# A change to a kernel

A Trainium2 kernel in raw Bass. Each change is traced through the code before it is run; then its result is given, and at the end why.

## The kernel

This version passes the check below. Parts that the changes do not touch are left out, as marked.

~~~python
from contextlib import ExitStack
import concourse.bass as bass
from concourse import mybir
F32 = mybir.dt.float32
F32R = mybir.dt.float32r
BF16 = mybir.dt.bfloat16
I32 = mybir.dt.int32
ALU = mybir.AluOpType
ACT = mybir.ActivationFunctionType
AX = mybir.AxisListType
EPS = 1e-5
NOWHERE = float(2 ** 20)
GROUP = 4
LEAD = 15
TILE = 128
def attention_and_experts(nc, x, ctx_in, wq_t, wq, wk_t, wk, wv_t, wv, wo, g2_rows, columns, b2_columns,
# ... lines 17 to 19 left out
    B, T, D = x.shape
# ... lines 21 to 26 left out
    E = lb_rows.shape[1]
    UNITS = down_t.shape[1]
    SHARED = UNITS - E
    BLOCK = GROUP * T
    NB = B // GROUP
    TURNS = NB - 5
    R = B * T
    NT = tile_ids.shape[1]
# ... lines 35 to 45 left out
    with top:
# ... lines 47 to 57 left out
        BEFORE = sb("before", [128, E, E])
# ... lines 59 to 72 left out
        with one:
# ... lines 74 to 213 left out
            def need(eng, s, n, r, top_value, per=GROUP, apart=False):
                if isinstance(r, int):
                    n = min(n, top_value)
                    if n > 0:
                        eng.wait_ge(s, n)
                elif apart:
                    assert n > 0
                    eng.wait_ge(s, n + per * r)
                    eng.sem_inc(passed, 1)
                else:
                    assert n > 0
                    eng.wait_ge(s, n + per * r)
            def valid(b):
                return 0 <= b < B
            def steps(eng, step):
                for i in range(-5, LEAD):
                    step(i, 0)
                with eng.Fori(0, TURNS) as r:
# ... lines 232 to 238 left out
            def _(sp):
# ... lines 240 to 282 left out
                for j in range(GROUP):
                    sp.wait_ge(send_full[j], 16 * NB)
            @block.gpsimd
            def _(pool):
# ... lines 287 to 301 left out
                def rank(s, r):
                    def then(k):
                        need(pool, ranking, 5 * s + k, r, 10 ** 6, 5)
                    need(pool, compared, 2 * s + 2, r, 2 * NB, 2)
# ... lines 306 to 323 left out
                def step(i, r):
# ... lines 325 to 347 left out
                    for first, js in ((14, (0, 1)), (15, (2,)), (16, (3,))):
                        s = (i - first) // 4
                        if i % 4 == first % 4 and 0 <= s < NB - 1:
                            for j in js:
                                need(pool, slot_ready, 4 * (s + 1), r, 4 * NB, 4, apart=True)
                                need(pool, send_full[j], 16 * (s + 1), r, 16 * NB, 16, apart=True)
# ... lines 354 to 356 left out
            def _(dve):
# ... lines 358 to 420 left out
                def score(s, r):
                    need(dve, negexp_ready, s + 2, r, NB + 1, 1)
                    nc.vector.tensor_scalar(EX1[:, :, :], EX[:, :, :], 1.0, None, ALU.add).then_inc(denominator, 1)
                    need(dve, denominator, s + 1, r, NB, 1)
                    need(dve, ranked, s + 1, r, NB + 1, 1)
                    nc.vector.reciprocal(SC[:, :, :], EX1[:, :, :]).then_inc(scored, 1)
                    need(dve, scored, s + 1, r, NB, 1)
# ... lines 428 to 432 left out
                def route(s, r):
                    def then(k):
                        need(dve, routing, RC * s + k, r, 10 ** 6, RC)
                    need(dve, ranked, s + 2, r, NB + 1, 1)
                    need(dve, off_done, s + 1, r, NB + 1, 1)
# ... lines 438 to 454 left out
                def step(i, r):
                    if i % 2 == 0 and valid(i - 8):
                        p = (i - 8) // 2
                        need(dve, lg_done, p + 1, r, B // 2, 2)
                        need(dve, negexp_ready, p // 2 + 1, r, NB + 1, 1)
# ... lines 460 to 496 left out
                    if i % 4 == 1 and 13 <= i < 13 + B:
                        s = (i - 13) // 4
                        need(dve, off_done, s + 2, r, NB + 1, 1)
                        need(dve, off_ready, s + 1, r, NB + 1, 1)
# ... lines 501 to 505 left out
                        need(dve, rows_ready, s + 1, r, NB, 1)
# ... lines 507 to 511 left out
                        need(dve, slot_ready, 4 * s, r, 4 * NB, 4)
# ... lines 513 to 526 left out
            def _(act):
                def step(i, r):
                    j = i % 4
                    if i % 2 == 0 and valid(i + 2):
# ... lines 531 to 533 left out
                        nc.scalar.activation(X1T[:, :, :].rearrange("p a b -> p (a b)"), tr_ps[:, 0:4 * T], ACT.Copy)\
                            .then_inc(x1t_ready, 1)
                    if valid(i + 2):
                        need(act, x2t_done, i + 3, r, B)
                        need(act, s_done, i + 1, r, B)
                        nc.scalar.activation(X2T[:, i % 2, :, :], x2t_ps[0:FH, :, 0:K], ACT.Copy)\
# ... lines 540 to 547 left out
                    if valid(i - 4):
# ... lines 549 to 551 left out
                        nc.scalar.activation(XNT[:, :, bass.ds(b * T + r * BLOCK, T)],
                                             tr_ps[:, 0:2 * T].rearrange("p (a b) -> p a b", b=T), ACT.Copy)\
                            .then_inc(xnt_ready, 1)
                        nc.scalar.activation(XNS[:, :, (b % 4) * T:(b % 4 + 1) * T],
                                             tr_ps[:, 0:2 * T].rearrange("p (a b) -> p a b", b=T), ACT.Copy)\
# ... lines 557 to 564 left out
                    if i % 4 == 2 and 10 <= i < 10 + B:
                        s = (i - 10) // 4
                        need(act, lg_ready, 2 * s + 2, r, B // 2, 2)
                        nc.scalar.activation(EX[:, :, :], LG[:, :, :], ACT.Exp, scale=-1.0).then_inc(negexp_ready, 1)
                    if valid(i + 4):
# ... lines 570 to 572 left out
                        nc.scalar.activation(N1[:, b % 4, :], X[:, b + GROUP * r, :], ACT.Identity,
                                             bias=NM[0:T, j, 4:5], scale=RS[0:T, j, 4:5]).then_inc(n1_ready, 1)
                    if valid(i - 3):
# ... lines 576 to 579 left out
                        nc.scalar.activation(XN[:, b % 2, :], X[:, b + GROUP * r, :], ACT.Identity,
                                             bias=NM[0:T, j, 3:4], scale=RS[0:T, j, 3:4]).then_inc(xn_ready, 1)
                    if isinstance(r, int) and 0 <= i < CHUNKS:
                        act.wait_ge(stage_full[i % 2], 16 * (i // 2 + 1))
                        n = CHUNK // 128
                        nc.scalar.activation(GUH[:, i * n:(i + 1) * n, :],
                                             STG[:, i % 2, :].rearrange("p (a b) -> p a b", b=128), ACT.Copy)\
                            .then_inc(whi_ready, 1)
                    if valid(i - 1):
# ... lines 589 to 591 left out
                        nc.scalar.activation(CT[:, b % 2, :, :].rearrange("p a b -> p (a b)"), ct_ps[0:FH, 0:2 * T],
                                             ACT.Copy).then_inc(ct_ready, 1)
# ... lines 594 to 597 left out
            def _(pe):
# ... lines 599 to 627 left out
                def step(i, r):
# ... lines 629 to 655 left out
                    if i % 2 == 0 and valid(i + 2):
# ... lines 657 to 660 left out
                        need(pe, off_ready, (i - 10) // 4 + 1, r, NB + 1, 1)
# ... lines 662 to 704 left out
                    if i % 2 == 1 and valid(i - 7):
# ... lines 706 to 709 left out
                        need(pe, off_ready, (i - 10) // 4 + 1, r, NB + 1, 1)
# ... lines 711 to 717 left out
                    if i % 4 == 1 and 13 <= i < 13 + B:
# ... lines 719 to 721 left out
                        need(pe, off_ready, s + 1, r, NB, 1)
# ... lines 723 to 730 left out
        with two:
            def s2(name, shape, dt=F32):
                return sb(name, shape, dt, two)
            PAIRS = NT // 2
# ... lines 735 to 737 left out
            WDH = s2("down_hi", [128, UNITS, D], F32R)
            WDL = s2("down_lo", [128, UNITS, D], F32R)
            WD = s2("down", [128, UNITS, D])
            XSH = s2("xn_hi", [128, 2, DT, BLOCK], F32R)
            XSL = s2("xn_lo", [128, 2, DT, BLOCK], F32R)
            SG = s2("silu", [128, 2, BLOCK])
            HF = s2("hidden", [128, 2, BLOCK])
# ... lines 745 to 748 left out
            TH = s2("tile_hidden", [TILE, 2, 2, TILE])
            THH = s2("tile_hidden_t_hi", [128, 2, 2 * TILE], F32R)
            THL = s2("tile_hidden_t_lo", [128, 2, 2 * TILE], F32R)
            YR = s2("returned", [128, 2, 2, GROUP, D])
            TOT = s2("totals", [128, 2, E])
            CNT = s2("counts", [128, E])
            INV = s2("counts_inv", [128, E])
            WM = s2("mean_weight", [128, E])
            EI = s2("expert_ids_sb", [128, E])
            TI = s2("tile_ids_sb", [128, NT])
            TS = s2("tile_starts_sb", [128, NK])
            HAS = s2("has_tile", [128, E, NK])
            TC = s2("tile_counts", [128, E])
            TCB = s2("tile_counts_before", [128, E, E])
            TF = s2("tile_first", [128, E])
            TE = s2("tile_end", [128, E])
            FL = s2("full_start", [128, E])
            TX = s2("tile_expert", [128, NT])
            TROW = s2("tile_row", [128, NT], I32)
            PK = s2("pair_units", [128, PAIRS])
            TABF = s2("tile_table_f", [128, PAIRS + 3])
            TAB = s2("tile_table", [128, PAIRS + 3], I32)
            ROWI = s2("row_ids_sb", [128, 1])
            OVER = s2("tile_overlap", [128, NT])
            ROWF = s2("tile_row_f", [128, NT])
            SKIP = s2("tile_skip", [128, NT])
            MINE = s2("tile_row_ids", [128, NT])
            SECOND = s2("is_second", [128, 2, 2])
            DESTF = s2("row_to_f", [128, 2, 2])
            DEST = s2("row_to", [128, 4, 2], I32)
            PAST = s2("past_expert", [128, NT, E])
            flat = YR[:, :, :, :, :].rearrange("p n w a d -> p (n w a d)")
            at_yo, at_sg = 8 * SW, 8 * SW + 4 * D
# ... lines 782 to 789 stand in the diff
            consts_full = sem("consts_full")
            tot_done = sem("tot_done")
            tot_ready = sem("tot_ready")
            mean_chain = sem("mean_chain")
            mean_ready = sem("mean_ready")
            plan = sem("plan")
            table_ready = sem("table_ready")
            dhi_ready = sem("dhi_ready")
            dlo_ready = sem("dlo_ready")
            xhi_ready = sem("xhi_ready")
            xlo_ready = sem("xlo_ready")
            g_done = sem("g_done")
            u_done = sem("u_done")
            silu_ready = sem("silu_ready")
            h_ready = sem("h_ready")
            hhi_ready = sem("hhi_ready")
            hlo_ready = sem("hlo_ready")
            d_done = sem("d_done")
            fin_ready = sem("fin_ready")
            tile_full = [sem(f"tile_full{j}") for j in range(4)]
            tt_done = sem("tile_t_done")
            tthi_ready = sem("tile_t_hi_ready")
            ttlo_ready = sem("tile_t_lo_ready")
            tg_done = sem("tile_gate_up_done")
            tsilu_ready = sem("tile_silu_ready")
            th_ready = sem("tile_hidden_ready")
            tht_done = sem("tile_hidden_t_done")
            thhi_ready = sem("tile_hidden_hi_ready")
            thlo_ready = sem("tile_hidden_lo_ready")
            ty_done = sem("tile_out_done")
            ty_ready = sem("tile_out_ready")
            ty_sent = [sem(f"tile_out_sent{j}") for j in range(2)]
            second_ready = sem("second_ready")
            destf_ready = sem("destf_ready")
            dest_ready = sem("dest_ready")
            returned = [sem(f"returned{j}") for j in range(2)]
            adding = sem("adding_returned")
            added = sem("added_returned")
            stored = sem("stored")
            passed2 = sem("passed_a_wait2")
            def need(eng, s, n, r, per, apart=False):
                if isinstance(r, int):
                    if n > 0:
                        eng.wait_ge(s, n)
                else:
                    assert n > 0
                    eng.wait_ge(s, n + per * r)
                    if apart:
                        eng.sem_inc(passed2, 1)
            def tiles(eng, step):
                first = 6
                turns = (PAIRS - 2 - first) // 4
                for i in range(first):
                    step(i, 0)
                with eng.Fori(0, turns) as r:
                    for i in range(first, first + 4):
                        step(i, r)
                for i in range(first + 4 * turns, PAIRS + DEPTH):
# ... lines 848 to 860 stand in the diff
                sp.dma_start(WD[:, :, :], down_t).then_inc(down_full, 16)
                for dst, src in ((EI, expert_ids), (TI, tile_ids), (TS, tile_starts), (ROWI, row_ids)):
                    sp.dma_start(dst[:, :], src).then_inc(consts_full, 16)
                for j in range(GROUP):
                    sp.wait_ge(sent[j], 32 * NB)
                sp.wait_ge(table_ready, 1)
                def load(p, r):
                    need(sp, tt_done, p - 3, r, 4, apart=True)
                    need(sp, destf_ready, p - 3, r, 4, apart=True)
                    for k in range(2):
                        row = sp.value_load(TROW[0:1, bass.ds(2 * p + k + 8 * r, 1)], min_val=0,
                                            max_val=E * R - TILE)
                        sp.dma_start(XT[:, p % 4, k, :], token_rows[bass.ds(row, TILE), :])\
                            .then_inc(tile_full[p % 4], 16)
                def step(i, r):
                    if pair(i + 2):
                        load(i + 2, r)
                load(0, 0)
                load(1, 0)
                tiles(sp, step)
                for j in range(2):
                    sp.wait_ge(ty_sent[j], 32 * PAIRS // 2)
                back = expert_rows.rearrange("(w b t) d -> t w b d", w=2, t=T)
                def fetch(n, r):
                    need(sp, added, 2 * (n - 1), r, 4)
                    for w in range(2):
                        sp.dma_start(YR[0:T, n % 2, w, :, :], back[:, w, bass.ds(GROUP * n + 2 * GROUP * r, GROUP), :])\
                            .then_inc(returned[n % 2], 16)
                def store(n, r):
                    need(sp, added, 2 * (n + 1), r, 4, apart=True)
                    rows = bass.ds(GROUP * n + 2 * GROUP * r, GROUP)
                    sp.dma_start(out_rows[:, rows, :], X[:, rows, :]).then_inc(stored, 16)
                fetch(0, 0)
                fetch(1, 0)
                with sp.Fori(0, (NB - 2) // 2) as r:
# ... lines 896 to 898 left out
                store(NB - 2, 0)
                store(NB - 1, 0)
                sp.wait_ge(stored, 16 * NB)
            @block2.gpsimd
            def _(pool):
                pool.wait_ge(slot_ready, 4 * NB)
                for j in range(GROUP):
                    pool.wait_ge(send_full[j], 16 * NB)
                    send(j)
                def step(i, r):
                    if pair(i - 4):
# ... lines 910 to 912 left out
                        for k in range(2):
                            nc.gpsimd.indirect_dma_start(
                                expert_rows, bass.IndirectOffsetOnAxis(ap=DEST[:, p % 4, k:k + 1], axis=0),
                                YO[:, p % 2, k, :], None, bounds_check=2 * R - 1, oob_is_err=False)\
# ... lines 917 to 919 left out
            def _(act):
                def halves(n, r):
                    need(act, g_done, 2 * (n - 1), r, 4)
                    need(act, u_done, 2 * (n - 1), r, 4)
                    nc.scalar.activation(XSH[:, n % 2, :, :], XNT[:, :, bass.ds(n * BLOCK + 2 * BLOCK * r, BLOCK)],
                                         ACT.Copy).then_inc(xhi_ready, 1)
                def unit(n, u, r):
                    q = SHARED * n + u
                    need(act, g_done, q + 1, r, 4)
                    need(act, h_ready, q - 1, r, 4)
                    nc.scalar.activation(SG[:, u, :], g_ps[:, u, 0:BLOCK], ACT.Silu).then_inc(silu_ready, 1)
                    need(act, h_ready, q + 1, r, 4)
                    need(act, d_done, q - 1, r, 4)
                    nc.scalar.activation(HH[:, u, :], HF[:, u, :], ACT.Copy).then_inc(hhi_ready, 1)
                def block_step(n, r):
                    unit(n, 0, r)
                    if n < NB - 1:
                        halves(n + 1, r)
                    unit(n, 1, r)
                def step(i, r):
                    if pair(i):
                        need(act, tt_done, i + 1, r, 4)
                        need(act, tg_done, i - 1, r, 4)
                        nc.scalar.activation(XTH[:, i % 2, :], d_ps[:, i % 2, :], ACT.Copy).then_inc(tthi_ready, 1)
                    if pair(i - 2):
                        p = i - 2
                        need(act, tht_done, p + 1, r, 4)
                        need(act, ty_done, p - 1, r, 4)
                        nc.scalar.activation(THH[:, p % 2, :], d_ps[:, 2 + p % 2, 0:2 * TILE], ACT.Copy)\
                            .then_inc(thhi_ready, 1)
                    if pair(i - 1):
                        p = i - 1
                        need(act, tg_done, p + 1, r, 4)
                        need(act, th_ready, p - 1, r, 4)
                        nc.scalar.activation(TSG[:, p % 2, :, :],
                                             g_ps[:, p % 2, :].rearrange("p (k g n) -> p k g n", k=2, g=2)[:, :, 0, :],
                                             ACT.Silu).then_inc(tsilu_ready, 1)
                    if pair(i - 3):
                        p = i - 3
                        need(act, ty_done, p + 1, r, 4)
                        need(act, ty_sent[p % 2], 32 * (p // 2), r, 64)
                        nc.scalar.activation(YO[:, p % 2, :, :].rearrange("p k d -> p (k d)"), u_ps[:, p % 2, :],
                                             ACT.Copy).then_inc(ty_ready, 1)
                halves(0, 0)
# ... lines 964 to 978 stand in the diff
                    need(dve, xhi_ready, n + 1, r, 2)
                    nc.vector.tensor_tensor(XSL[:, n % 2, :, :], XNT[:, :, bass.ds(n * BLOCK + 2 * BLOCK * r, BLOCK)],
                                            XSH[:, n % 2, :, :].bitcast(F32), ALU.subtract).then_inc(xlo_ready, 1)
                def unit(n, u, r):
                    q = SHARED * n + u
                    need(dve, u_done, q + 1, r, 4)
                    need(dve, silu_ready, q + 1, r, 4)
                    need(dve, hlo_ready, q - 1, r, 4)
                    need(dve, hhi_ready, q - 1, r, 4)
                    nc.vector.tensor_tensor(HF[:, u, :], u_ps[:, u, 0:BLOCK], SG[:, u, :], ALU.mult)\
                        .then_inc(h_ready, 1)
                    need(dve, hhi_ready, q + 1, r, 4)
                    need(dve, d_done, q - 1, r, 4)
                    nc.vector.tensor_tensor(HL[:, u, :], HF[:, u, :], HH[:, u, :].bitcast(F32), ALU.subtract)\
                        .then_inc(hlo_ready, 1)
                def finish(n, r):
                    need(dve, d_done, SHARED * (n + 1), r, 4)
                    for j in range(GROUP):
                        row = GROUP * n + j + 2 * GROUP * r
                        nc.vector.tensor_tensor(X[:, row, :], d_ps[0:T, j, 0:D], X[:, row, :], ALU.add)\
                            .then_inc(fin_ready, 1)
                def add_returned(n, w, r):
                    rows = bass.ds(GROUP * n + 2 * GROUP * r, GROUP)
                    need(dve, fin_ready, GROUP * (n + 1), r, 2 * GROUP)
                    need(dve, added, 2 * n + w, r, 4)
# ... lines 1004 to 1018 stand in the diff
                        need(dve, tg_done, i - 1, r, 4)
                        nc.vector.tensor_tensor(XTL[:, i % 2, :], d_ps[:, i % 2, :], XTH[:, i % 2, :].bitcast(F32),
                                                ALU.subtract).then_inc(ttlo_ready, 1)
                    if pair(i - 2):
                        p = i - 2
                        need(dve, thhi_ready, p + 1, r, 4)
                        need(dve, ty_done, p - 1, r, 4)
                        nc.vector.tensor_tensor(THL[:, p % 2, :], d_ps[:, 2 + p % 2, 0:2 * TILE],
                                                THH[:, p % 2, :].bitcast(F32), ALU.subtract).then_inc(thlo_ready, 1)
                    if pair(i - 1):
                        p = i - 1
                        need(dve, tsilu_ready, p + 1, r, 4)
                        need(dve, tht_done, p - 1, r, 4)
                        nc.vector.tensor_tensor(TH[:, p % 2, :, :],
                                                g_ps[:, p % 2, :].rearrange("p (k g n) -> p k g n", k=2, g=2)[:, :, 1, :],
                                                TSG[:, p % 2, :, :], ALU.mult).then_inc(th_ready, 1)
                    if pair(i):
                        at = bass.ds(2 * i + 8 * r, 2)
                        need(dve, tile_full[i % 4], 32 * (i // 4 + 1), r, 32)
                        need(dve, destf_ready, i - 1, r, 4)
                        nc.vector.tensor_tensor(SECOND[:, i % 2, :], XT[:, i % 4, :, D + 1], MINE[:, at], ALU.is_gt)\
                            .then_inc(second_ready, 1)
                    if pair(i - 1):
                        p = i - 1
                        need(dve, second_ready, p + 1, r, 4)
                        need(dve, dest_ready, p - 1, r, 4)
                        nc.vector.scalar_tensor_tensor(out=DESTF[:, p % 2, :], in0=SECOND[:, p % 2, :],
                                                       scalar=float(R), in1=XT[:, p % 4, :, D], op0=ALU.mult,
                                                       op1=ALU.add).then_inc(destf_ready, 1)
                    if pair(i - 2):
                        p = i - 2
                        need(dve, destf_ready, p + 1, r, 4)
                        need(dve, ty_sent[p % 2], 32 * (p // 2 - 1), r, 64)
                        nc.vector.tensor_tensor(DEST[:, p % 4, :], DESTF[:, p % 2, :],
                                                SKIP[:, bass.ds(2 * p + 8 * r, 2)], ALU.add).then_inc(dest_ready, 1)
                halves(0, 0)
                dve.wait_ge(tot_done, 1)
                nc.vector.tensor_reduce(TOT[:, :, :], d_ps[:, 0, :].rearrange("p (w b e) -> p w e b", w=2, e=E),
                                        AX.X, ALU.add).then_inc(tot_ready, 1)
                dve.wait_ge(tot_ready, 1)
                nc.vector.tensor_scalar(CNT[:, :], TOT[:, 1, :], 1.0, None, ALU.max).then_inc(mean_chain, 1)
                dve.wait_ge(mean_chain, 1)
                nc.vector.reciprocal(INV[:, :], CNT[:, :]).then_inc(mean_chain, 1)
                dve.wait_ge(mean_chain, 2)
                nc.vector.tensor_tensor(WM[:, :], TOT[:, 0, :], INV[:, :], ALU.mult).then_inc(mean_ready, 1)
                for u in range(SHARED):
# ... lines 1065 to 1072 stand in the diff
                tile = TI[:, :].unsqueeze(2).broadcast_to([128, NT, E])
                dve.wait_ge(consts_full, 64)
                nc.vector.tensor_tensor(HAS[:, :, :], count.unsqueeze(2).broadcast_to([128, E, NK]),
                                        TS[:, :].unsqueeze(1).broadcast_to([128, E, NK]), ALU.is_gt).then_inc(plan, 1)
                nc.vector.tensor_scalar(FL[:, :], count, -float(TILE), None, ALU.add).then_inc(plan, 1)
                dve.wait_ge(plan, 2)
                nc.vector.tensor_reduce(TC[:, :], HAS[:, :, :], AX.X, ALU.add).then_inc(plan, 1)
                dve.wait_ge(plan, 3)
                nc.vector.tensor_tensor(TCB[:, :, :], BEFORE[:, :, :], TC[:, :].unsqueeze(1).broadcast_to([128, E, E]),
                                        ALU.mult).then_inc(plan, 1)
                dve.wait_ge(plan, 4)
                nc.vector.tensor_reduce(TF[:, :], TCB[:, :, :], AX.X, ALU.add).then_inc(plan, 1)
                dve.wait_ge(plan, 5)
                nc.vector.tensor_tensor(TE[:, :], TF[:, :], TC[:, :], ALU.add).then_inc(plan, 1)
                nc.vector.tensor_tensor(A1[:, :, :], tile, over_tiles(TF[:, :]), ALU.subtract).then_inc(plan, 1)
                dve.wait_ge(plan, 7)
# ... lines 1089 to 1094 stand in the diff
                                               in1=over_tiles(ER[:, :]), op0=ALU.max, op1=ALU.add).then_inc(plan, 1)
                dve.wait_ge(plan, 11)
                nc.vector.tensor_scalar(TX[:, :], TX[:, :], float(E - 1), None, ALU.min).then_inc(plan, 1)
                dve.wait_ge(plan, 12)
                nc.vector.tensor_tensor(OH[:, :, :], TX[:, :].unsqueeze(2).broadcast_to([128, NT, E]),
                                        over_tiles(EI[:, :]), ALU.is_equal).then_inc(plan, 1)
                nc.vector.memset(TABF[:, :], 0.0).then_inc(plan, 1)
                pairs = TX[:, :].rearrange("p (i k) -> p i k", k=2)
                nc.vector.scalar_tensor_tensor(out=PK[:, :], in0=pairs[:, :, 1], scalar=float(1 << FIELD),
                                               in1=pairs[:, :, 0], op0=ALU.mult, op1=ALU.add).then_inc(plan, 1)
                dve.wait_ge(plan, 15)
                nc.vector.tensor_tensor(A2[:, :, :], A1[:, :, :], OH[:, :, :], ALU.mult).then_inc(plan, 1)
                dve.wait_ge(plan, 16)
# ... lines 1108 to 1113 stand in the diff
                nc.vector.tensor_scalar(TABF[:, 1:PAIRS + 1], PK[:, :], float(GATE_UP), None, ALU.mult)\
                    .then_inc(plan, 1)
                dve.wait_ge(plan, 19)
                nc.vector.scalar_tensor_tensor(out=TABF[:, 3:PAIRS + 3], in0=PK[:, :],
                                               scalar=float(GATE_UP << 2 * FIELD), in1=TABF[:, 3:PAIRS + 3],
                                               op0=ALU.mult, op1=ALU.add).then_inc(plan, 1)
                dve.wait_ge(plan, 20)
                nc.vector.tensor_copy(TAB[:, :], TABF[:, :]).then_inc(table_ready, 1)
                nc.vector.tensor_tensor(A1[:, :, :], tile, over_tiles(TF[:, :]), ALU.subtract).then_inc(plan, 1)
                dve.wait_ge(plan, 21)
                nc.vector.scalar_tensor_tensor(out=A2[:, :, :], in0=A1[:, :, :], scalar=float(TILE),
                                               in1=over_tiles(ER[:, :]), op0=ALU.mult, op1=ALU.add).then_inc(plan, 1)
                dve.wait_ge(plan, 22)
                nc.vector.tensor_tensor(A1[:, :, :], A2[:, :, :], OH[:, :, :], ALU.mult).then_inc(plan, 1)
                dve.wait_ge(plan, 23)
                nc.vector.tensor_reduce(ROWF[:, :], A1[:, :, :], AX.X, ALU.add).then_inc(plan, 1)
                dve.wait_ge(plan, 24)
                nc.vector.tensor_tensor(OVER[:, :], ROWF[:, :], PAST[:, :, 0], ALU.subtract).then_inc(plan, 1)
# ... lines 1132 to 1149 stand in the diff
            @block2.tensor
            def _(pe):
                def gate_up(n, u, r):
                    q = SHARED * n + u
                    if u == 0:
                        need(pe, xhi_ready, n + 1, r, 2)
                        need(pe, xlo_ready, n + 1, r, 2)
                    for g, ps, free, done in ((0, g_ps, silu_ready, g_done), (1, u_ps, h_ready, u_done)):
                        need(pe, free, q - 1, r, 4)
                        k = 0
                        for kt in range(DT):
                            at = (u * DT + kt) * 2 + g
                            for w, v in ((GUH, XSH), (GUH, XSL), (GUL, XSH)):
                                last = nc.tensor.matmul(ps[:, u, 0:BLOCK], w[:, at, :], v[:, n % 2, kt, :],
                                                        start=k == 0, stop=k == 3 * DT - 1)
                                k += 1
                        last.then_inc(done, 1)
                def down(n, u, r):
                    q = SHARED * n + u
                    need(pe, hlo_ready, q + 1, r, 4)
                    need(pe, hhi_ready, q + 1, r, 4)
                    if u == 0:
                        need(pe, fin_ready, GROUP * n, r, 2 * GROUP)
                    for j in range(GROUP):
                        k = 0
                        for h, w in ((HH, WDH), (HH, WDL), (HL, WDH)):
                            last = nc.tensor.matmul(d_ps[0:T, j, 0:D], h[:, u, j * T:(j + 1) * T], w[:, u, :],
                                                    start=u == 0 and k == 0, stop=u == 1 and k == 2)
                            k += 1
                    last.then_inc(d_done, 1)
                guh, gul, wdh, wdl = (w.rearrange("p a n -> p (a n)") for w in
                                      (GUH[:, :, :], GUL[:, :, :], WDH[:, :, :], WDL[:, :, :]))
# ... lines 1182 to 1186 left out
                def step(i, r):
# ... lines 1188 to 1199 left out
                    if pair(i - 2):
# ... lines 1201 to 1203 left out
                        for k in range(2):
                            last = nc.tensor.transpose(d_ps[:, 2 + p % 2, k * TILE:(k + 1) * TILE],
                                                       TH[:, p % 2, k, :], ID[:, :])
                        last.then_inc(tht_done, 1)
                    if pair(i - 1):
                        p = i - 1
                        need(pe, tthi_ready, p + 1, r, 4)
                        need(pe, ttlo_ready, p + 1, r, 4)
                        need(pe, th_ready, p - 1, r, 4)
                        for k in range(2):
                            at = offset(table, k, GATE_UP)
                            n = 0
                            for kt in range(DT):
                                cols = slice((k * DT + kt) * TILE, (k * DT + kt + 1) * TILE)
                                for w, v in ((guh, XTH), (gul, XTH), (guh, XTL)):
                                    last = nc.tensor.matmul(g_ps[:, p % 2, k * 256:(k + 1) * 256], v[:, p % 2, cols],
                                                            w[:, bass.ds(at + kt * 2 * TILE, 2 * TILE)],
                                                            start=n == 0, stop=n == 3 * DT - 1)
                                    n += 1
                        last.then_inc(tg_done, 1)
                    if pair(i - 3):
                        p = i - 3
                        need(pe, thhi_ready, p + 1, r, 4)
                        need(pe, thlo_ready, p + 1, r, 4)
                        need(pe, ty_ready, p - 1, r, 4)
                        for k in range(2):
                            at = offset(table, 2 + k, D)
                            for n, (w, v) in enumerate(((wdh, THH), (wdl, THH), (wdh, THL))):
                                last = nc.tensor.matmul(u_ps[:, p % 2, k * D:(k + 1) * D],
                                                        v[:, p % 2, k * TILE:(k + 1) * TILE],
                                                        w[:, bass.ds(at, D)],
                                                        start=n == 0, stop=n == 2)
# ... lines 1236 to 1261 stand in the diff
           L0_ffn_lb_bias, L0_ffn_expert_gate_w, L0_ffn_expert_up_w, L0_ffn_expert_down_w, L0_ffn_shared_gate_w,
           L0_ffn_shared_up_w, L0_ffn_shared_down_w):
    import numpy as np
    import concourse.bacc as bacc
    from concourse.bass_utils import run_bass_kernel_spmd
    a = np.asarray
    T = x.shape[1]
    E = L0_ffn_lb_bias.shape[0]
    tokens = x.shape[0] * T
    tiles = 2 * tokens // 128 + E
    rows = lambda v: np.broadcast_to(v.astype(np.float32), (128, v.shape[0]))
    cols = lambda v: a(v).reshape(2, 128).T
    halves = lambda w: a(w).reshape(-1, 128, a(w).shape[-1])
    gate = np.concatenate([halves(L0_ffn_shared_gate_w), a(L0_ffn_expert_gate_w)])
    up = np.concatenate([halves(L0_ffn_shared_up_w), a(L0_ffn_expert_up_w)])
    gate_up = np.stack([gate, up], axis=1).reshape(-1, 2, 128, 2, 128).transpose(4, 0, 3, 1, 2).reshape(128, -1)
    shared_down = a(L0_ffn_shared_down_w).T.reshape(2, 128, -1)
    down = np.concatenate([shared_down, a(L0_ffn_expert_down_w).transpose(0, 2, 1)]).transpose(1, 0, 2)
    ins = {
        "x": a(x), "ctx_in": a(ctx_768),
        "wq_t": a(L0_xattn_Wq).T, "wq": a(L0_xattn_Wq), "wk_t": a(L0_xattn_Wk).T, "wk": a(L0_xattn_Wk),
        "wv_t": a(L0_xattn_Wv).T, "wv": a(L0_xattn_Wv), "wo": a(L0_xattn_Wo),
        "g2_rows": np.broadcast_to(a(L0_xattn_ln2_g), (128, 192)),
        "columns": np.stack([cols(v) for v in (L0_xattn_ln1_g, L0_xattn_ln1_b, L0_xattn_bq, L0_xattn_bk,
                                               L0_xattn_bv)], axis=1),
        "b2_columns": a(L0_xattn_ln2_b).reshape(2, 96).T,
        "bo": a(L0_xattn_bo).reshape(1, -1),
        "gate_w_t": a(L0_ffn_gate_w).T,
        "lb_rows": np.broadcast_to(a(L0_ffn_lb_bias), (T, 8)),
        "gate_up_t": gate_up, "down_t": down,
        "region_rows": rows(np.arange(E) * tokens), "expert_ids": rows(np.arange(E)),
        "tile_ids": rows(np.arange(tiles)), "tile_starts": rows(np.arange(0, tokens, 128)),
        "token_ids": np.arange(tokens).reshape(-1, T).T.astype(np.float32),
# ... lines 1295 to 1308 left out
~~~

## The check

Each version is built for the chip and then run in the instruction-level simulator with its race detector on. The run must end, and the outputs must be finite and agree with the reference within bounds. A version can fail by a data race, a semaphore race, a deadlock, NaN or inf, wrong values, a read of memory that it has not written, or a refusal by the build. The simulator fills memory that was never written with NaN and refuses most reads of bytes that still belong to an earlier tile.

## Change 1, to the kernel above

~~~diff
--- before.py
+++ after.py
@@ -782,8 +782,8 @@
             XT = flat[:, 0:at_yo].rearrange("p (s k d) -> p s k d", s=4, k=2)
             YO = flat[:, at_yo:at_sg].rearrange("p (s k d) -> p s k d", s=2, k=2)
             TSG = flat[:, at_sg:at_sg + 4 * TILE].rearrange("p (s k n) -> p s k n", s=2, k=2)
-            A1, A2, OH = (a.rearrange("p a b -> p (a b)")[:, 0:NT * E].rearrange("p (j e) -> p j e", e=E)
-                          for a in (SG[:, :, :], HF[:, :, :], TH[:, :, :, :].rearrange("p a b c -> p (a b) c")))
+            A1, A2 = (YO[:, a, :, :].rearrange("p k (j e) -> p (k j) e", e=E) for a in range(2))
+            OH = TH[:, :, :, :].rearrange("p s k (j e) -> p (s k j) e", e=E)
             g_ps = two.enter_context(nc.psum_tensor("g_ps", [128, 2, 512], F32))
             u_ps = two.enter_context(nc.psum_tensor("u_ps", [128, 2, 512], F32))
             d_ps = two.enter_context(nc.psum_tensor("d_ps", [128, GROUP, 512], F32))
@@ -848,13 +848,7 @@
                     step(i, 0)
             def pair(p):
                 return 0 <= p < PAIRS
-            def blocks(eng, block_step):
-                block_step(1, 0)
-                with eng.Fori(0, (NB - 4) // 2) as r:
-                    for n in (2, 3):
-                        block_step(n, r)
-                for n in (NB - 2, NB - 1):
-                    block_step(n, 0)
+            FIRST = 4
             block2 = two.enter_context(nc.Block())
             @block2.sync
             def _(sp):
@@ -964,15 +958,16 @@
                 act.wait_ge(down_full, 16)
                 for u in range(SHARED):
                     nc.scalar.activation(WDH[:, u, :], WD[:, u, :], ACT.Copy).then_inc(dhi_ready, 1)
-                unit(0, 0, 0)
-                unit(0, 1, 0)
-                act.wait_ge(mean_ready, 1)
-                for e in range(E):
-                    nc.scalar.activation(WDH[:, SHARED + e, :], WD[:, SHARED + e, :], ACT.Copy,
-                                         scale=WM[:, e:e + 1]).then_inc(dhi_ready, 1)
-                halves(1, 0)
+                for n in range(FIRST):
+                    block_step(n, 0)
+                    if n == 0:
+                        act.wait_ge(mean_ready, 1)
+                    for e in range(4 * n, min(4 * n + 4, E)):
+                        nc.scalar.activation(WDH[:, SHARED + e, :], WD[:, SHARED + e, :], ACT.Copy,
+                                             scale=WM[:, e:e + 1]).then_inc(dhi_ready, 1)
                 tiles(act, step)
-                blocks(act, block_step)
+                for n in range(FIRST, NB):
+                    block_step(n, 0)
             @block2.vector
             def _(dve):
                 def halves(n, r):
@@ -1004,15 +999,19 @@
                     need(dve, returned[n % 2], 32 * (n // 2 + 1), r, 32)
                     nc.vector.tensor_tensor(X[:, rows, :], YR[0:T, n % 2, w, :, :], X[:, rows, :], ALU.add)\
                         .then_inc(added, 1)
-                def block_step(n, r):
-                    unit(n, 0, r)
+                def block_step(n, returns):
+                    unit(n, 0, 0)
                     if n < NB - 1:
-                        halves(n + 1, r)
-                    if n > 1:
-                        finish(n - 1, r)
-                    add_returned(n - 1, 0, r)
-                    unit(n, 1, r)
-                    add_returned(n - 1, 1, r)
+                        halves(n + 1, 0)
+                    if n > 0 and n != FIRST:
+                        finish(n - 1, 0)
+                    if returns:
+                        add_returned(2 * (n - FIRST), 0, 0)
+                        add_returned(2 * (n - FIRST), 1, 0)
+                    unit(n, 1, 0)
+                    if returns and n < NB - 1:
+                        add_returned(2 * (n - FIRST) + 1, 0, 0)
+                        add_returned(2 * (n - FIRST) + 1, 1, 0)
                 def step(i, r):
                     if pair(i):
                         need(dve, tthi_ready, i + 1, r, 4)
@@ -1065,8 +1064,7 @@
                     dve.wait_ge(dhi_ready, u + 1)
                     nc.vector.tensor_tensor(WDL[:, u, :], WD[:, u, :], WDH[:, u, :].bitcast(F32),
                                             ALU.subtract).then_inc(dlo_ready, 1)
-                unit(0, 0, 0)
-                unit(0, 1, 0)
+                block_step(0, False)
                 def over_tiles(a):
                     return a.unsqueeze(1).broadcast_to([128, NT, E])
                 count = TOT[:, 1, :]
@@ -1089,6 +1087,7 @@
                 nc.vector.tensor_tensor(PAST[:, :, :], over_tiles(TE[:, :]), tile, ALU.is_le).then_inc(plan, 1)
                 nc.vector.scalar_tensor_tensor(out=A2[:, :, :], in0=A1[:, :, :], scalar=float(TILE),
                                                in1=over_tiles(FL[:, :]), op0=ALU.mult, op1=ALU.min).then_inc(plan, 1)
+                block_step(1, False)
                 dve.wait_ge(plan, 9)
                 nc.vector.tensor_reduce(TX[:, :], PAST[:, :, :], AX.X, ALU.add).then_inc(plan, 1)
                 nc.vector.scalar_tensor_tensor(out=A1[:, :, :], in0=A2[:, :, :], scalar=0.0,
@@ -1108,6 +1107,7 @@
                 nc.vector.tensor_reduce(PAST[:, :, 0], A2[:, :, :], AX.X, ALU.add).then_inc(plan, 1)
                 units = float(SHARED + (SHARED << FIELD))
                 nc.vector.tensor_scalar(PK[:, :], PK[:, :], units, None, ALU.add).then_inc(plan, 1)
+                block_step(2, False)
                 dve.wait_ge(plan, 18)
                 nc.vector.tensor_copy(TROW[:, :], PAST[:, :, 0]).then_inc(table_ready, 1)
                 nc.vector.tensor_scalar(MINE[:, :], PAST[:, :, 0], ROWI[:, 0:1], None, ALU.add).then_inc(table_ready, 1)
@@ -1132,18 +1132,19 @@
                 dve.wait_ge(plan, 25)
                 nc.vector.tensor_scalar(SKIP[:, :], OVER[:, :], ROWI[:, 0:1], NOWHERE, ALU.is_gt, ALU.mult)\
                     .then_inc(plan, 1)
-                finish(0, 0)
                 for e in range(E):
                     u = SHARED + e
                     dve.wait_ge(dhi_ready, u + 1)
                     nc.vector.scalar_tensor_tensor(out=WDL[:, u, :], in0=WD[:, u, :],
                                                    scalar=WM[:, e:e + 1], in1=WDH[:, u, :].bitcast(F32),
                                                    op0=ALU.mult, op1=ALU.subtract).then_inc(dlo_ready, 1)
-                halves(1, 0)
+                block_step(3, False)
+                finish(FIRST - 1, 0)
                 dve.wait_ge(table_ready, 3)
                 dve.wait_ge(plan, 26)
                 tiles(dve, step)
-                blocks(dve, block_step)
+                for n in range(FIRST, NB):
+                    block_step(n, True)
                 finish(NB - 1, 0)
                 add_returned(NB - 1, 0, 0)
                 add_returned(NB - 1, 1, 0)
@@ -1236,26 +1237,27 @@
                         last.then_inc(ty_done, 1)
                 nc.tensor.matmul(d_ps[:, 0, :], ONES[:, :], ROUTE[:, :, :, :].rearrange("p w b e -> p (w b e)"),
                                  start=True, stop=True).then_inc(tot_done, 1)
-                gate_up(0, 0, 0)
-                gate_up(0, 1, 0)
-                pe.wait_ge(dlo_ready, SHARED)
-                pe.wait_ge(tot_ready, 1)
-                down(0, 0, 0)
-                down(0, 1, 0)
-                pe.wait_ge(fin_ready, GROUP)
-                pe.wait_ge(h_ready, SHARED)
+                def block_step(n):
+                    gate_up(n, 0, 0)
+                    if n > 0 and n != FIRST:
+                        down(n - 1, 1, 0)
+                    gate_up(n, 1, 0)
+                    if n == 0:
+                        pe.wait_ge(dlo_ready, SHARED)
+                        pe.wait_ge(tot_ready, 1)
+                    down(n, 0, 0)
+                for n in range(FIRST):
+                    block_step(n)
+                down(FIRST - 1, 1, 0)
+                pe.wait_ge(fin_ready, GROUP * FIRST)
+                pe.wait_ge(h_ready, SHARED * FIRST)
                 pe.wait_ge(table_ready, 3)
                 pe.wait_ge(dlo_ready, UNITS)
                 tiles(pe, step)
                 pe.wait_ge(th_ready, PAIRS)
                 pe.wait_ge(ty_ready, PAIRS)
-                def block_step(n, r):
-                    gate_up(n, 0, r)
-                    if n > 1:
-                        down(n - 1, 1, r)
-                    gate_up(n, 1, r)
-                    down(n, 0, r)
-                blocks(pe, block_step)
+                for n in range(FIRST, NB):
+                    block_step(n)
                 down(NB - 1, 1, 0)
 def kernel(x, ctx_768, L0_xattn_ln1_g, L0_xattn_ln1_b, L0_xattn_ln2_g, L0_xattn_ln2_b, L0_xattn_Wq, L0_xattn_bq,
            L0_xattn_Wk, L0_xattn_bk, L0_xattn_Wv, L0_xattn_bv, L0_xattn_Wo, L0_xattn_bo, L0_ffn_gate_w,
~~~

### Trace

1. The diff, in order:
   - A1 and A2 move from SG and HF into YO slots 0 and 1 (inside YR). OH becomes a full view of TH.
   - `blocks` and its Fori go, and `FIRST = 4` comes.
   - ACT: `block_step(n, 0)` for n = 0..3 before `tiles`, with expert WDH copies four per block; n = 4.. after `tiles`.
   - DVE: `block_step(n, returns)` with add_returned two groups per block.
   - DVE plan: block steps 0 to 3 are threaded between plan stages. `finish(0, 0)` and `halves(1, 0)` go, and `finish(FIRST - 1, 0)` comes.
   - PE: a new block_step; the waits before `tiles` become fin_ready 16 and h_ready 8.

2. Sizes. The total matmul fills `d_ps[:, 0, :]` (512 columns) from ROUTE "(w b e)" with w=2 and E=8, so B=32 and NB=8. `u_ps[:, p % 2, k * D:(k + 1) * D]` with two k in 512 columns fits D=256. Can the new views match [128, NT, E]? YO[:, a] is 2*256 = 512 values, which gives 64 by 8. TH is 2*2*128 = 512, again 64 by 8. This requires NT=64, that is 3584 tokens and T=112. The old code sliced TH to NT*E, so NT is at most 64; BLOCK=448 fits a bank of 512 and T fits 128 partitions. The shape of x, which fixes T, is not printed. Everything printed is consistent with 64, but this remains the one open shape. The merged axes (k j) and (s k j) are contiguous, so the views are legal.

3. Who else writes YO bytes while A1 and A2 live? XT is `flat[:, 0:at_yo]` and TSG starts at at_sg, so the early `load(0, 0)` and `load(1, 0)` after table_ready 1 land outside YO. The first other writer is ACT's YO copy, which needs ty_done 1. PE reaches that only after `pe.wait_ge(dlo_ready, UNITS)`. DVE issues expert WDL after waiting plan 24 and plan 25, and plan 24 is the ROWF reduce, the last read of A1; A2's last read is plan 23. Closed. `fetch` into YR waits on all ty_sent, later still.

4. Is each view written before it is read? A1 is written at plan 7, then A2 at 9 reads it. OH is written at 13 and read at 16 and 23. TH's next writer is DVE's own tile step, after waits that saw 23. SG and HF are now free for `unit` during the plan, and the plan no longer names them.

5. Plan waits around the inserted blocks: `block_step(1)` sits before `dve.wait_ge(plan, 9)`, `block_step(2)` before wait 18. Neither increments plan, so the counts 9, 18 and 26 stay. The unit operands (u_ps, SG, HF, HH, HL) and X do not meet TX, PK or PAST.

6. Blocks 0 and 1 by hand. PE: gate_up(0,0), gate_up(0,1), waits dlo 2 and tot_ready, down(0,0) needs hlo 1. DVE runs unit(0,0), halves(1), unit(0,1); ACT runs the same order, so xhi 2 comes after h work both sides reach. Block 1: gate_up(1,0) needs xhi 2 and xlo 2, silu 1, h 1. down(0,1) needs hlo 2, issued in block 0. DVE finish(0) needs d_done 2, satisfied by down(0,1). down(1,0) needs fin_ready 4, from finish(0), which precedes unit(1,1). No cycle.

7. Does ACT's expert work cause a cycle? Before e = 0 it waits mean_ready, which DVE incremented before block 0. Experts 0..3 follow block 0, and 4..7 follow block 1, reaching dhi_ready 10. DVE waits up to 10 after its block 2, while ACT then sits at most in block 3 waiting on h_ready. ACT's block 2 partner is DVE's already-issued block 2. Closed.

8. Slot reuse. halves(n+1) waits g_done and u_done 2n, covering block n-1, the last user of that XSH slot. XSL follows xhi_ready, hence the same order. For q=7, HH and HL wait d_done 6, covering q=5, the slot's last user. HF waits hlo and hhi 6, covering q=5.

9. Entry to tiles. PE block 3 ends with down(3,0); then down(3,1) makes d_done 8. DVE finish(3) waits d_done 8 and makes fin_ready 16. PE waits 16 and h_ready 8, so d_ps, u_ps and, through silu before h, g_ps are read out. DVE reaches finish(3) before its own table waits. XSH and XSL slot 0 for block 4 must survive tiles, where slot 1 did before. The XTH and XTL allocations are in left-out lines; the printed tile writes name XTH and XTL, not XSH.

10. Leaving tiles. PE waits th_ready and ty_ready PAIRS. d_ps reads were already awaited by matmuls needing tthi, ttlo, thhi and thlo. Block 4 skips down(3,1) on PE and finish(3) on DVE, both already done. down(4,0) needs fin_ready 16, met. finish(4) in block 5 needs d_done 10, met by down(4,1). Last: finish(7) needs 16, met by the final down(7,1).

11. Returned groups. Block 4 adds 0 and 1, block 5 adds 2 and 3, block 6 adds 4 and 5, block 7 adds 6, and the tail adds 7. The fin needs: group 5 wants 24, and block 6 has issued finish(5), giving 24. Group 6 wants 28, and finish(6) precedes it in block 7. The tail's 7 wants 32 after finish(7). The added waits run 2n+w = 0..15 with no gap.

12. Against SP: fetch(n) waits added 2(n-1), so slot n % 2 is freed after group n-2. Group 2's fetch needs added 2, which block 4 supplies before block 5 wants it. store(n) waits added 2(n+1), after the last writer of those X rows. The adds that SP waits for before it fetches a group are issued on DVE before the wait on returned that wants that group, so the DVE wait on returned cannot close a cycle. The left-out loop body of SP is not altered.

13. PSUM groups: down(n,0) starts a bank and down(n,1) ends it, with only gate_up between, in g_ps and u_ps. The Trainium skill's PSUM page says a `first_mm` clears bits only in its own bank and quadrants, so the partial sum in d_ps stands. The bank crossing of engines is ordered by fin_ready and d_done.

14. Weighing. No race or cycle appears. The riskiest new access is A1 and A2 in YO, closed by the plan 24 wait followed by dlo_ready UNITS. The remaining doubt is whether NT equals 64, where a mismatch would be refused at build. A pass is forecast.

Verdict before the run: it passes the check (chance of passing: 84 in 100).

### Result

The version passed the check.

## Why change 1 passed

A near version failed with a data race:

~~~text
RaceCondition: Single-core race (core 0)
WRITE(silu) without proper synchronization with prior op WRITE(silu) which is DVE instruction #779, but this WRITE is only synchronized with DVE instructions through #771.
Prior Instruction I-5408 : DVE TensorTensor out=[dt.float32@silu_set:[[896, 128], [1, 512]]] in=[dt.float32@tile_ids_sb_set:[[64, 128], [1, 64], [0, 8]], dt.float32@tile_first_set:[[8, 128], [0, 64], [1, 8]]] op=AluOpType.subtract  update:S[plan]++1
Current Instruction I-5094 : ACT Activation wait:S[h_ready]>=1 out=[dt.float32@silu_set:[[896, 128], [1, 448]]] in=[dt.float32@g_ps_set:[[1024, 128], [1, 448]], 0, 1, 0] func=ActivationFunctionType.Silu  update:S[silu_ready]++1
~~~

From that version to this one:

~~~diff
--- before.py
+++ after.py
@@ -783,6 +783,6 @@
             YO = flat[:, at_yo:at_sg].rearrange("p (s k d) -> p s k d", s=2, k=2)
             TSG = flat[:, at_sg:at_sg + 4 * TILE].rearrange("p (s k n) -> p s k n", s=2, k=2)
-            A1, A2, OH = (a.rearrange("p a b -> p (a b)")[:, 0:NT * E].rearrange("p (j e) -> p j e", e=E)
-                          for a in (SG[:, :, :], HF[:, :, :], TH[:, :, :, :].rearrange("p a b c -> p (a b) c")))
+            A1, A2 = (YO[:, a, :, :].rearrange("p k (j e) -> p (k j) e", e=E) for a in range(2))
+            OH = TH[:, :, :, :].rearrange("p s k (j e) -> p (s k j) e", e=E)
             g_ps = two.enter_context(nc.psum_tensor("g_ps", [128, 2, 512], F32))
             u_ps = two.enter_context(nc.psum_tensor("u_ps", [128, 2, 512], F32))
@@ -963,5 +963,5 @@
                     if n == 0:
                         act.wait_ge(mean_ready, 1)
-                    for e in range(n * E // FIRST, (n + 1) * E // FIRST):
+                    for e in range(4 * n, min(4 * n + 4, E)):
                         nc.scalar.activation(WDH[:, SHARED + e, :], WD[:, SHARED + e, :], ACT.Copy,
                                              scale=WM[:, e:e + 1]).then_inc(dhi_ready, 1)
~~~

A block's `unit` can now run while the plan is still being computed. ACT writes `SG[:, u, :]` after waiting only for `g_done` q+1 and `h_ready` q-1, and in block 1 neither follows a plan step.

The near version kept A1 in SG. Its message pairs DVE's tile_ids minus tile_first write to silu with an ACT Silu that waits for `h_ready` >= 1. That wait gives q = 2, which is `unit(1, 0)`. The message does not say which of the two A1 subtracts it was; likely the first. In the original kernel, `unit(1, 0)` came after `tiles`, behind PE's `pe.wait_ge(table_ready, 3)` and `pe.wait_ge(dlo_ready, UNITS)`.

The line `A1, A2 = (YO[:, a, :, :]...` removes the overlap. ACT first writes YO after `ty_done`. PE gets there only past `dlo_ready` UNITS, and DVE earns that after `dve.wait_ge(plan, 24)`, A1's last read. The rule comes from the message: two writes of the same bytes by different engines, here DVE and ACT, need an ordering wait.

The expert split also matters. With two experts per block, the last two `dhi_ready` counts follow ACT's block 3, which needs `h_ready` 7. DVE issues block 3 only after `dhi_ready` 10, so that split would likely deadlock (the near version had it, but its message reports only the race). Four per block reaches 10 before block 2.

On a chip. No chip run of this version is shown, and a pass in the simulator leaves that open.

The trace in hindsight. The forecast was right. Steps 3 and 4 decided it: YO's next writer is behind `dlo_ready` UNITS, and the plan no longer names SG or HF. Step 7 closed the `dhi_ready` cycle, with 2 + 8 = 10 reached after ACT's block 1.

Recounting gives plan increments up to 26, A2 last read at 23, A1 at 24, `fin_ready` 16 before `tiles`, and added waits 0 to 15.

Step 2 left NT open; the message's `[64, 128]` stride of tile_ids settles NT = 64, and silu's 896 = 2 * 448 settles T = 112. Step 9 rested on the left-out allocations of XTH and XTL, and step 12 on SP's left-out loop body; the pass shows no fault there in the simulator.

To carry over. When work is moved into the span where scratch views alias its buffers, list every engine's next write to those bytes and find the wait that follows the scratch's last read. Also check that each count awaited before a moved block is earned by work the other engine issues before its matching block.
